# Layer-0 feed-forward moved to bf16 matmuls, with fp32 activations carried as three bf16 parts

A Trainium2 kernel in Tile, reviewed for correctness before it was run.

## The reference

~~~python
import numpy as np
import jax
import jax.numpy as jnp
def _softmax(x, axis=-1):
    return jax.nn.softmax(x, axis=axis)
def _gelu(x):
    return jax.nn.gelu(x, approximate=True)
def _silu(x):
    return jax.nn.silu(x)
def _sigmoid(x):
    return jax.nn.sigmoid(x)
def _layernorm(x, axis=-1, eps=1e-05):
    m = jnp.mean(x, axis=axis, keepdims=True)
    v = jnp.var(x, axis=axis, keepdims=True)
    return (x - m) / jnp.sqrt(v + eps)
def _scatter_add(tgt, idx, src, axis=0):
    return tgt.at[idx].add(src)
def _segment_sum(src, seg, n):
    return jax.ops.segment_sum(src, seg, n)
kernel_name = 'mk_seq_postln_d2_jaxref_r8_2a2c57'
def setup_inputs(seed: int=0):
    np.random.seed(seed)
    _w = jnp.asarray
    def _L0_attn_setup():
        import jax, jax.numpy as jnp
        import numpy as np
        B, S, H = (1, 256, 512)
        NH = 32
        Q_LORA, KV_LORA = (192, 64)
        QK_NOPE, QK_ROPE = (128, 64)
        Q_HEAD = QK_NOPE + QK_ROPE
        V_HEAD = 128
        key = jax.random.key(seed)
        ks = jax.random.split(key, 12)
        def lin(k, out_d, in_d):
            s = 1.0 / np.sqrt(in_d)
            return jax.random.uniform(k, (out_d, in_d), jnp.float32, -s, s)
        return {'hidden_size': jax.random.normal(ks[0], (B, S, H), jnp.float32), 'Wq_c': lin(ks[1], Q_LORA, H), 'bq_c': jnp.zeros((Q_LORA,), jnp.float32), 'Wq_up': lin(ks[2], NH * Q_HEAD, Q_LORA), 'bq_up': jnp.zeros((NH * Q_HEAD,), jnp.float32), 'Wkv_c': lin(ks[3], KV_LORA + QK_ROPE, H), 'bkv_c': jnp.zeros((KV_LORA + QK_ROPE,), jnp.float32), 'Wkv_up': lin(ks[4], NH * (QK_NOPE + V_HEAD), KV_LORA), 'bkv_up': jnp.zeros((NH * (QK_NOPE + V_HEAD),), jnp.float32), 'Wo': lin(ks[5], H, V_HEAD), 'bo': jnp.zeros((H,), jnp.float32)}
    _L0_attn_in = _L0_attn_setup()
    def _L0_ffn_setup():
        import jax, jax.numpy as jnp
        import numpy as np
        B, S, H, I = (4, 256, 512, 1376)
        def _dequant(wq, scale):
            return wq.astype(jnp.float32) * scale[:, None]
        key = jax.random.key(seed)
        ks = jax.random.split(key, 7)
        x = jax.random.normal(ks[0], (B, S, H), dtype=jnp.float32)
        gate_wq = jax.random.randint(ks[1], (I, H), -128, 128, dtype=jnp.int32)
        up_wq = jax.random.randint(ks[2], (I, H), -128, 128, dtype=jnp.int32)
        down_wq = jax.random.randint(ks[3], (H, I), -128, 128, dtype=jnp.int32)
        gate_scale = jax.random.uniform(ks[4], (I,), dtype=jnp.float32) * 0.01 + 0.0001
        up_scale = jax.random.uniform(ks[5], (I,), dtype=jnp.float32) * 0.01 + 0.0001
        down_scale = jax.random.uniform(ks[6], (H,), dtype=jnp.float32) * 0.01 + 0.0001
        return {'x': x, 'gate_wq': gate_wq, 'up_wq': up_wq, 'down_wq': down_wq, 'gate_scale': gate_scale, 'up_scale': up_scale, 'down_scale': down_scale}
    _L0_ffn_in = _L0_ffn_setup()
    def _L1_attn_setup():
        import jax, jax.numpy as jnp
        import numpy as np
        H = 32
        DN = 128
        DR = 64
        DV = 128
        DQ = DN + DR
        HID = 512
        NEG_INF = -1e+30
        key = jax.random.key(seed)
        k0, k1, k2, k3 = jax.random.split(key, 4)
        B, S = (4, 128)
        hidden_states = jax.random.normal(k0, (B, S, HID), dtype=jnp.float32)
        wq = jax.random.normal(k1, (HID, H * DQ), dtype=jnp.float32) * 0.02
        wkv = jax.random.normal(k2, (HID, H * (DN + DV) + DR), dtype=jnp.float32) * 0.02
        wo = jax.random.normal(k3, (H * DV, HID), dtype=jnp.float32) * 0.02
        return {'hidden_states': hidden_states, 'wq': wq, 'wkv': wkv, 'wo': wo}
    _L1_attn_in = _L1_attn_setup()
    def _L1_ffn_setup():
        import jax, jax.numpy as jnp
        import numpy as np
        import math
        E, DK, R = (8, 32, 16)
        SCALING = 16.0 / 16.0
        key = jax.random.key(seed)
        ks = jax.random.split(key, 7)
        Bt, S, Din, Dout = (4, 256, 512, 512)
        x = jax.random.normal(ks[0], (Bt, S, Din), jnp.float32)
        W = jax.random.normal(ks[1], (Dout, Din), jnp.float32) * 0.02
        b = jnp.zeros((Dout,), jnp.float32)
        Wq = jax.random.normal(ks[2], (E * DK, Din), jnp.float32) * 0.02
        Wk = jax.random.normal(ks[3], (E * DK, Din), jnp.float32) * 0.02
        A = jax.random.normal(ks[4], (E, R, Din), jnp.float32) * 0.02
        Bm = jax.random.normal(ks[5], (E, Dout, R), jnp.float32) * 0.02
        return {'x': x, 'W': W, 'b': b, 'Wq': Wq, 'Wk': Wk, 'A': A, 'Bm': Bm}
    _L1_ffn_in = _L1_ffn_setup()
    _d = {'L0_attn_hidden_size': _L0_attn_in['hidden_size'], 'L0_attn_Wq_c': _L0_attn_in['Wq_c'], 'L0_attn_bq_c': _L0_attn_in['bq_c'], 'L0_attn_Wq_up': _L0_attn_in['Wq_up'], 'L0_attn_bq_up': _L0_attn_in['bq_up'], 'L0_attn_Wkv_c': _L0_attn_in['Wkv_c'], 'L0_attn_bkv_c': _L0_attn_in['bkv_c'], 'L0_attn_Wkv_up': _L0_attn_in['Wkv_up'], 'L0_attn_bkv_up': _L0_attn_in['bkv_up'], 'L0_attn_Wo': _L0_attn_in['Wo'], 'L0_attn_bo': _L0_attn_in['bo'], 'L0_ffn_gate_wq': _L0_ffn_in['gate_wq'], 'L0_ffn_up_wq': _L0_ffn_in['up_wq'], 'L0_ffn_down_wq': _L0_ffn_in['down_wq'], 'L0_ffn_gate_scale': _L0_ffn_in['gate_scale'], 'L0_ffn_up_scale': _L0_ffn_in['up_scale'], 'L0_ffn_down_scale': _L0_ffn_in['down_scale'], 'L1_attn_wq': _L1_attn_in['wq'], 'L1_attn_wkv': _L1_attn_in['wkv'], 'L1_attn_wo': _L1_attn_in['wo'], 'L1_ffn_W': _L1_ffn_in['W'], 'L1_ffn_b': _L1_ffn_in['b'], 'L1_ffn_Wq': _L1_ffn_in['Wq'], 'L1_ffn_Wk': _L1_ffn_in['Wk'], 'L1_ffn_A': _L1_ffn_in['A'], 'L1_ffn_Bm': _L1_ffn_in['Bm']}
    _x0 = _d['L0_attn_hidden_size']
    _d['L0_attn_hidden_size'] = jax.random.normal(jax.random.fold_in(jax.random.key(seed), 1), (4, 256, 512), dtype=_x0.dtype)
    del _x0
    return _d
def reference(L0_attn_hidden_size, L0_attn_Wq_c, L0_attn_bq_c, L0_attn_Wq_up, L0_attn_bq_up, L0_attn_Wkv_c, L0_attn_bkv_c, L0_attn_Wkv_up, L0_attn_bkv_up, L0_attn_Wo, L0_attn_bo, L0_ffn_gate_wq, L0_ffn_up_wq, L0_ffn_down_wq, L0_ffn_gate_scale, L0_ffn_up_scale, L0_ffn_down_scale, L1_attn_wq, L1_attn_wkv, L1_attn_wo, L1_ffn_W, L1_ffn_b, L1_ffn_Wq, L1_ffn_Wk, L1_ffn_A, L1_ffn_Bm):
    def _L0_attn_ref(hidden_size, Wq_c, bq_c, Wq_up, bq_up, Wkv_c, bkv_c, Wkv_up, bkv_up, Wo, bo):
        import jax, jax.numpy as jnp
        import numpy as np
        B, S, H = (1, 256, 512)
        NH = 32
        Q_LORA, KV_LORA = (192, 64)
        QK_NOPE, QK_ROPE = (128, 64)
        Q_HEAD = QK_NOPE + QK_ROPE
        V_HEAD = 128
        b, s, _ = hidden_size.shape
        q_c = hidden_size @ Wq_c.T + bq_c
        q = (q_c @ Wq_up.T + bq_up).reshape(b, s, NH, Q_HEAD).transpose(0, 2, 1, 3)
        kv = hidden_size @ Wkv_c.T + bkv_c
        kv_nope, kv_rope = (kv[..., :KV_LORA], kv[..., KV_LORA:])
        kvu = (kv_nope @ Wkv_up.T + bkv_up).reshape(b, s, NH, QK_NOPE + V_HEAD).transpose(0, 2, 1, 3)
        k_nope, v = (kvu[..., :QK_NOPE], kvu[..., QK_NOPE:])
        k_rope = jnp.broadcast_to(kv_rope[:, None, :, :], (b, NH, s, QK_ROPE))
        k = jnp.concatenate([k_nope, k_rope], axis=-1)
        scores = jnp.einsum('bhqd,bhkd->bhqk', q, k) / np.sqrt(Q_HEAD)
        attn = jax.nn.softmax(scores, axis=-1)
        o = jnp.einsum('bhqk,bhkv->bhqv', attn, v)
        out = jnp.einsum('bhsv,Hv->bsH', o, Wo) + bo
        return out
    def _L0_ffn_ref(x, gate_wq, up_wq, down_wq, gate_scale, up_scale, down_scale):
        import jax, jax.numpy as jnp
        import numpy as np
        B, S, H, I = (4, 256, 512, 1376)
        def _dequant(wq, scale):
            return wq.astype(jnp.float32) * scale[:, None]
        gate_w = _dequant(gate_wq, gate_scale)
        up_w = _dequant(up_wq, up_scale)
        down_w = _dequant(down_wq, down_scale)
        gate = jax.nn.silu(jnp.einsum('bsh,ih->bsi', x, gate_w))
        up = jnp.einsum('bsh,ih->bsi', x, up_w)
        intermediate = gate * up
        return jnp.einsum('bsi,hi->bsh', intermediate, down_w)
    def _L1_attn_ref(hidden_states, wq, wkv, wo):
        import jax, jax.numpy as jnp
        import numpy as np
        H = 32
        DN = 128
        DR = 64
        DV = 128
        DQ = DN + DR
        HID = 512
        NEG_INF = -1e+30
        B, S, D = hidden_states.shape
        q = jnp.einsum('bsd,de->bse', hidden_states, wq).reshape(B, S, H, DQ)
        kv = jnp.einsum('bsd,de->bse', hidden_states, wkv)
        k = kv[..., :H * DN].reshape(B, S, H, DN)
        v = kv[..., H * DN:H * (DN + DV)].reshape(B, S, H, DV)
        scale = DQ ** (-0.5)
        scores = jnp.einsum('bqhd,bkhd->bhqk', q[..., :DN], k) * scale
        causal = jnp.tril(jnp.ones((S, S), dtype=bool))
        scores = jnp.where(causal[None, None], scores, NEG_INF)
        probs = jax.nn.softmax(scores, axis=-1)
        attn = jnp.einsum('bhqk,bkhd->bqhd', probs, v).reshape(B, S, H * DV)
        return jnp.einsum('bse,ed->bsd', attn, wo)
    def _L1_ffn_ref(x, W, b, Wq, Wk, A, Bm):
        import jax, jax.numpy as jnp
        import numpy as np
        import math
        E, DK, R = (8, 32, 16)
        SCALING = 16.0 / 16.0
        Bt, S, Din = x.shape
        result = jnp.einsum('bsi,oi->bso', x, W) + b
        q = jnp.einsum('bsi,ni->bsn', x, Wq).reshape(Bt, S, E, DK)
        k = jnp.einsum('bsi,ni->bsn', x, Wk).reshape(Bt, S, E, DK)
        scores = jnp.einsum('bsed,bsed->bse', q, k) / math.sqrt(DK)
        w = jax.nn.softmax(scores, axis=-1)
        h = jnp.einsum('bsi,eri->bser', x, A)
        combined = jnp.einsum('bse,bser,eor->bso', w, h, Bm) * SCALING
        return result + combined
    x = L0_attn_hidden_size
    x = _layernorm(x + _L0_attn_ref(x, L0_attn_Wq_c, L0_attn_bq_c, L0_attn_Wq_up, L0_attn_bq_up, L0_attn_Wkv_c, L0_attn_bkv_c, L0_attn_Wkv_up, L0_attn_bkv_up, L0_attn_Wo, L0_attn_bo), axis=-1)
    x = _layernorm(x + _L0_ffn_ref(x, L0_ffn_gate_wq, L0_ffn_up_wq, L0_ffn_down_wq, L0_ffn_gate_scale, L0_ffn_up_scale, L0_ffn_down_scale), axis=-1)
    x = _layernorm(x + _L1_attn_ref(x, L1_attn_wq, L1_attn_wkv, L1_attn_wo), axis=-1)
    x = _layernorm(x + _L1_ffn_ref(x, L1_ffn_W, L1_ffn_b, L1_ffn_Wq, L1_ffn_Wk, L1_ffn_A, L1_ffn_Bm), axis=-1)
    return x
_drawn_inputs = setup_inputs
def setup_inputs(seed=0):
    import zlib
    import numpy as np
    out = dict(_drawn_inputs(seed))
    spreads = {'L0_attn_bq_c': (0.0, 0.8),
     'L0_attn_bq_up': (0.0, 0.8),
     'L0_attn_bkv_c': (0.0, 0.1),
     'L0_attn_bkv_up': (0.0, 0.1),
     'L0_attn_bo': (0.0, 0.1),
     'L1_ffn_b': (0.0, 0.1)}
    factors = {'L1_attn_wq': 4.038,
     'L1_ffn_Wq': 8.0,
     'L1_ffn_Wk': 8.0,
     'L1_ffn_A': 4.771,
     'L1_ffn_Bm': 4.776}
    for name, (base, spread) in spreads.items():
        noise = np.random.default_rng([zlib.crc32(name.encode()), seed]).standard_normal(out[name].shape)
        drawn = base * np.exp(spread * noise) if base else spread * noise
        out[name] = jnp.asarray(drawn.astype(out[name].dtype))
    for name, factor in factors.items():
        out[name] = (out[name] * factor).astype(out[name].dtype)
    return out
~~~

## The kernel before

This version passed the check below.

~~~python
import math
from contextlib import ExitStack
import concourse.bass as bass
import concourse.tile as tile
from concourse import mybir
from concourse._compat import with_exitstack
from concourse.masks import make_identity
F32 = mybir.dt.float32
I32 = mybir.dt.int32
AF = mybir.ActivationFunctionType
ALU = mybir.AluOpType
AX = mybir.AxisListType
PSUM = bass.MemoryType.PSUM
P = 128
B, S, D = 4, 256, 512
N = B * S
NT = N // P
DC = D // P
NH = 32
GH = 4
NG = NH // GH
DN, DR, DV = 128, 64, 128
RQ, RKV = 192, 64
RQ2 = RQ // 2
I = 1376
IW = [min(P, I - c) for c in range(0, I, P)]
NI = len(IW)
E, DK, R = 8, 32, 16
EPS = 1e-5
NEG = -1e30
QSCALE = 1.0 / math.sqrt(DN + DR)
@with_exitstack
def tile_decoder2(ctx: ExitStack, tc: tile.TileContext, a: dict, out: bass.AP):
    nc = tc.nc
    const = ctx.enter_context(tc.tile_pool(name="const", bufs=1))
    wts = ctx.enter_context(tc.tile_pool(name="wts", bufs=2))
    small = ctx.enter_context(tc.tile_pool(name="small", bufs=4))
    ps = ctx.enter_context(tc.tile_pool(name="ps", bufs=2, space=PSUM))
    def bank(tag, shape=(P, 512)):
        return ps.tile(list(shape), F32, tag=tag, name=f"ps_{tag}")
    def wload(tag, shape, src):
        t = wts.tile(shape, F32, tag=tag, name=f"w_{tag}")
        nc.sync.dma_start(out=t, in_=src)
        return t
    def mm(o, pairs):
        for i, (l, r) in enumerate(pairs):
            nc.tensor.matmul(o, l, r, start=(i == 0), stop=(i == len(pairs) - 1))
    ident = const.tile([P, P], F32, name="ident")
    make_identity(nc, ident)
    mask = const.tile([P, 2, P], F32, name="mask")
    nc.gpsimd.memset(mask, 0.0)
    nc.gpsimd.affine_select(
        out=mask, in_=mask, pattern=[[0, 2], [-1, P]], compare_op=ALU.is_ge,
        fill=NEG, base=0, channel_multiplier=1,
    )
    x = const.tile([P, NT, D], F32, name="x")
    xT = const.tile([P, DC, N], F32, name="xT")
    rows = const.tile([P, 3, D], F32, name="rows")
    gsc = const.tile([P, NI], F32, name="gsc")
    usc = const.tile([P, NI], F32, name="usc")
    def layernorm(t, transposed=True):
        xt = x[:, t, :]
        st = small.tile([P, 6], F32, name="st")
        nc.vector.bn_stats(st, xt)
        mv = small.tile([P, 2], F32, name="mv")
        nc.vector.bn_aggr(mv, st)
        ve = small.tile([P, 1], F32, name="ve")
        nc.vector.tensor_scalar(ve, mv[:, 1:2], EPS, None, ALU.add)
        sd = small.tile([P, 1], F32, name="sd")
        nc.scalar.activation(sd, ve, AF.Sqrt)
        rs = small.tile([P, 1], F32, name="rs")
        nc.vector.reciprocal(rs, sd)
        nc.vector.tensor_scalar(xt, xt, mv[:, 0:1], rs, ALU.subtract, ALU.mult)
        if transposed:
            tp = bank("t", (P, DC, P))
            for d in range(DC):
                nc.tensor.transpose(tp[:, d, :], x[:, t, d * P:(d + 1) * P], ident)
            nc.vector.tensor_copy(xT[:, :, t * P:(t + 1) * P], tp)
    def drive(units, scores, softmax, transposes, output):
        pending = None
        for h in range(NH):
            todo = units(h + 1)
            n = -(-len(todo) // (2 * B))
            for b in range(B):
                sc = scores(h, b)
                for u in todo[2 * b * n:(2 * b + 1) * n]:
                    u()
                if pending:
                    pT = transposes(*pending)
                for u in todo[(2 * b + 1) * n:(2 * b + 2) * n]:
                    u()
                if pending:
                    output(pending[0], pending[1], pT)
                pending = (h, b, softmax(sc))
        output(pending[0], pending[1], transposes(*pending))
    with tc.tile_pool(name="l0", bufs=1) as l0, tc.tile_pool(name="l0b", bufs=2) as l0b:
        wqc = l0.tile([P, DC, RQ], F32, name="wqc")
        nc.sync.dma_start(out=wqc, in_=a["wqc"])
        for c in range(DC):
            nc.sync.dma_start(out=xT[:, c, :], in_=a["xT"][:, c, :])
        wkvc = l0.tile([P, DC, RKV + 2 * DR], F32, name="wkvc")
        nc.sync.dma_start(out=wkvc, in_=a["wkvc"])
        cb = l0.tile([P, 4], F32, name="cb")
        nc.sync.dma_start(out=cb[:RQ2, 0:2], in_=a["bqc"])
        nc.sync.dma_start(out=cb[:RKV, 2:3], in_=a["bkvc"][:RKV])
        nc.sync.dma_start(out=cb[:, 3:4], in_=a["bkvc"][RKV:])
        def load_q0(g):
            t = wts.tile([RQ2 + 1, 2, GH * (DN + DR)], F32, tag="wa", name="wq0")
            nc.sync.dma_start(out=t[:RQ2, 0, :], in_=a["wqu0"][g])
            nc.sync.dma_start(out=t[:, 1, :], in_=a["wqu1"][g])
            return t
        def load_k0(g):
            return wload("wb", [RKV + 1, GH * DN], a["wku"][g])
        def load_v0(g):
            return wload("wc", [RKV + 1, GH * DV], a["wvu"][g])
        wq, wk, wv = {0: load_q0(0)}, {0: load_k0(0)}, {0: load_v0(0)}
        nc.sync.dma_start(out=x, in_=a["x"])
        nc.sync.dma_start(out=rows, in_=a["rows"])
        wv[1] = load_v0(1)
        nc.sync.dma_start(out=gsc, in_=a["gsc"])
        nc.sync.dma_start(out=usc, in_=a["usc"])
        wo0 = l0.tile([P, D], F32, name="wo0")
        nc.sync.dma_start(out=wo0, in_=a["wo0"])
        qcT = l0.tile([RQ2 + 1, 2, N], F32, name="qcT")
        cT = l0.tile([RKV + 1, N], F32, name="cT")
        krT = l0.tile([P, N], F32, name="krT")
        nc.vector.memset(qcT[RQ2:RQ2 + 1, 1, :], 1.0)
        nc.vector.memset(cT[RKV:RKV + 1, :], 1.0)
        for hf in range(2):
            cols = bass.ts(hf, 512)
            for m in range(2):
                pj = bank("p")
                mm(pj[:RQ2], [(wqc[:, c, m * RQ2:(m + 1) * RQ2], xT[:, c, cols]) for c in range(DC)])
                nc.vector.tensor_scalar(qcT[:RQ2, m, cols], pj[:RQ2], cb[:RQ2, m:m + 1], None, ALU.add)
            pj = bank("p")
            mm(pj[:RKV], [(wkvc[:, c, :RKV], xT[:, c, cols]) for c in range(DC)])
            nc.vector.tensor_scalar(cT[:RKV, cols], pj[:RKV], cb[:RKV, 2:3], None, ALU.add)
            pj = bank("p")
            mm(pj, [(wkvc[:, c, RKV:], xT[:, c, cols]) for c in range(DC)])
            nc.vector.tensor_scalar(krT[:, cols], pj, cb[:, 3:4], None, ALU.add)
        for t in range(NT):
            nc.gpsimd.tensor_tensor(x[:, t, :], x[:, t, :], rows[:, 0, :], ALU.add)
        oacc = l0.tile([P, N], F32, name="oacc")
        qn, kn, qr, v = {}, {}, {}, {}
        def units0(h):
            if h >= NH:
                return []
            g, hh = divmod(h, GH)
            qn[h] = l0b.tile([P, N], F32, tag="qn", name=f"qn{h}")
            kn[h] = l0b.tile([P, N], F32, tag="kn", name=f"kn{h}")
            if hh == 1 and g < NG - 2:
                wv[g + 2] = load_v0(g + 2)
            if hh == 1 and g < NG - 1:
                wq[g + 1], wk[g + 1] = load_q0(g + 1), load_k0(g + 1)
            def q_unit(dst, c0, hf):
                cols = bass.ts(hf, 512)
                pj = bank("p")
                mm(pj, [
                    (wq[g][:RQ2, 0, c0:c0 + P], qcT[:RQ2, 0, cols]),
                    (wq[g][:, 1, c0:c0 + P], qcT[:, 1, cols]),
                ])
                nc.scalar.activation(dst[:, cols], pj, AF.Copy, scale=QSCALE)
            def k_unit(hf):
                cols = bass.ts(hf, 512)
                pj = bank("p")
                mm(pj, [(wk[g][:, hh * DN:(hh + 1) * DN], cT[:, cols])])
                nc.vector.tensor_copy(kn[h][:, cols], pj)
            todo = [lambda hf=hf: q_unit(qn[h], hh * DN, hf) for hf in range(2)]
            todo += [lambda hf=hf: k_unit(hf) for hf in range(2)]
            if h % 2 == 0:
                qr[h // 2] = l0b.tile([P, N], F32, tag="qr", name=f"qr{h}")
                c0 = GH * DN + hh * DR
                todo += [lambda hf=hf: q_unit(qr[h // 2], c0, hf) for hf in range(2)]
            return todo
        def v_units0(g, ts_):
            if g >= NG:
                return []
            if g not in v:
                v[g] = l0b.tile([P, NT, GH * DV], F32, tag="v", name=f"v{g}")
            def unit(t):
                pj = bank("p")
                mm(pj, [(cT[:, t * P:(t + 1) * P], wv[g])])
                nc.scalar.copy(v[g][:, t, :], pj)
            return [lambda t=t: unit(t) for t in ts_]
        def all_units0(nxt):
            g, hh = divmod(nxt - 1, GH)
            return units0(nxt) + v_units0(g + 1, range(2 * hh, 2 * hh + 2))
        def scores0(h, b):
            g, r0 = h // GH, (h % 2) * DR
            sc = bank("s", (P, 2, S))
            keys = bass.ts(b, S)
            for qt in range(2):
                qs = bass.ts(2 * b + qt, P)
                mm(sc[:, qt, :], [
                    (qn[h][:, qs], kn[h][:, keys]),
                    (qr[h // 2][r0:r0 + DR, qs], krT[r0:r0 + DR, keys]),
                ])
            nmx = small.tile([P, 2], F32, name="nmx")
            nc.vector.tensor_reduce(nmx, sc, AX.X, ALU.max, negate=True)
            pr = l0b.tile([P, 2, S], F32, tag="pr", name="pr", bufs=3)
            sm = small.tile([P, 2], F32, name="sm")
            for qt in range(2):
                nc.scalar.activation(
                    pr[:, qt, :], sc[:, qt, :], AF.Exp, bias=nmx[:, qt:qt + 1],
                    accum_out=sm[:, qt:qt + 1],
                )
            return pr, sm
        def softmax0(sc):
            pr, sm = sc
            rc = small.tile([P, 2], F32, name="rc")
            nc.vector.reciprocal(rc, sm)
            for qt in range(2):
                nc.vector.tensor_scalar(pr[:, qt, :], pr[:, qt, :], rc[:, qt:qt + 1], None, ALU.mult)
            return pr
        def transposes0(h, b, pr):
            tp = bank("t", (P, 2, S))
            for kt in range(2):
                for qt in range(2):
                    nc.tensor.transpose(
                        tp[:, kt, qt * P:(qt + 1) * P], pr[:, qt, kt * P:(kt + 1) * P], ident
                    )
            pT = l0b.tile([P, 2, S], F32, tag="pT", name="pT")
            nc.vector.tensor_copy(pT, tp)
            return pT
        def output0(h, b, pT):
            g, hh = divmod(h, GH)
            po = bank("o", (P, S))
            mm(po, [(v[g][:, 2 * b + kt, hh * DV:(hh + 1) * DV], pT[:, kt, :]) for kt in range(2)])
            acc = oacc[:, b * S:(b + 1) * S]
            if h == 0:
                nc.vector.tensor_copy(acc, po)
            else:
                nc.vector.tensor_tensor(acc, po, acc, ALU.add)
        for u in units0(0) + v_units0(0, range(NT)):
            u()
        drive(all_units0, scores0, softmax0, transposes0, output0)
        for t in range(NT):
            pj = bank("p")
            mm(pj, [(oacc[:, t * P:(t + 1) * P], wo0)])
            nc.vector.tensor_tensor(x[:, t, :], pj, x[:, t, :], ALU.add)
            layernorm(t)
    def load1(tag, name, g):
        return wload(tag, [P, GH, GH * DN], a[name][g])
    with tc.tile_pool(name="f0", bufs=1) as f0, tc.tile_pool(name="f0b", bufs=2) as f0b:
        wd = f0.tile([P, NI, D], F32, name="wd")
        hT = [f0.tile([P, N], F32, tag=f"hT{c}", name=f"hT{c}") for c in range(NI)]
        def load_int(dst, src, w, name, shape):
            wi = f0b.tile(shape, I32, tag="wi" + name, name="wi" + name)
            nc.sync.dma_start(out=wi[:w], in_=src)
            nc.gpsimd.tensor_copy(dst, wi[:w])
        def load_gu(c):
            w, got = IW[c], []
            for name in ("wg", "wu"):
                wf = f0b.tile([P, DC, w], F32, tag=name, name=name)
                src = a[name][:, c * DC * P:c * DC * P + DC * w].rearrange("p (d i) -> p d i", d=DC)
                load_int(wf, src, P, name, [P, DC, w])
                got.append(wf)
            return got
        ahead = load_gu(0)
        for c, w in enumerate(IW):
            wg, wu = ahead
            if c + 1 < NI:
                ahead = load_gu(c + 1)
            load_int(wd[:w, c, :], a["wd"][c * P:c * P + w, :], w, "wd", [P, D])
            for hf in range(2):
                cols = bass.ts(hf, 512)
                pg = bank("p")
                mm(pg[:w], [(wg[:, d, :], xT[:, d, cols]) for d in range(DC)])
                pu = bank("s")
                mm(pu[:w], [(wu[:, d, :], xT[:, d, cols]) for d in range(DC)])
                sg = f0b.tile([P, 512], F32, name="sg")
                nc.scalar.activation(sg[:w], pg[:w], AF.Silu, scale=gsc[:w, c:c + 1])
                nc.vector.scalar_tensor_tensor(
                    hT[c][:w, cols], pu[:w], usc[:w, c:c + 1], sg[:w], ALU.mult, ALU.mult
                )
        wq = {0: load1("wa", "wq1", 0)}
        wk = {0: load1("wb", "wk1", 0)}
        wv = {0: load1("wc", "wv1", 0), 1: load1("wc", "wv1", 1)}
        wo = {}
        for t in range(NT):
            po = bank("o")
            mm(po, [(hT[c][:w, t * P:(t + 1) * P], wd[:w, c, :]) for c, w in enumerate(IW)])
            y = f0b.tile([P, D], F32, name="y")
            nc.vector.tensor_tensor(y, po, rows[:, 1, :], ALU.mult)
            nc.gpsimd.tensor_tensor(x[:, t, :], x[:, t, :], y, ALU.add)
            layernorm(t)
    with tc.tile_pool(name="l1", bufs=2) as l1:
        qn, kn, v, att = {}, {}, {}, {}
        def units1(h):
            if h >= NH:
                return []
            g, hh = divmod(h, GH)
            qn[h] = l1.tile([P, N], F32, tag="qn", name=f"qn{h}")
            kn[h] = l1.tile([P, N], F32, tag="kn", name=f"kn{h}")
            if hh == 1:
                if g < NG - 2:
                    wv[g + 2] = load1("wc", "wv1", g + 2)
                if g < NG - 1:
                    wq[g + 1], wk[g + 1] = load1("wa", "wq1", g + 1), load1("wb", "wk1", g + 1)
                wo[g] = load1("wd", "wo1", g)
            def proj(w, hf):
                cols = bass.ts(hf, 512)
                pj = bank("p")
                mm(pj, [(w[:, d, hh * DN:(hh + 1) * DN], xT[:, d, cols]) for d in range(DC)])
                return pj, cols
            def q_unit(hf):
                pj, cols = proj(wq[g], hf)
                nc.scalar.activation(qn[h][:, cols], pj, AF.Copy, scale=QSCALE)
            def k_unit(hf):
                pj, cols = proj(wk[g], hf)
                nc.vector.tensor_copy(kn[h][:, cols], pj)
            return [lambda hf=hf, f=f: f(hf) for f in (q_unit, k_unit) for hf in range(2)]
        def v_units1(g, ts_):
            if g >= NG:
                return []
            if g not in v:
                v[g] = l1.tile([P, NT, GH * DV], F32, tag="v", name=f"v{g}")
            def unit(t):
                pj = bank("p")
                mm(pj, [(xT[:, d, t * P:(t + 1) * P], wv[g][:, d, :]) for d in range(DC)])
                nc.scalar.copy(v[g][:, t, :], pj)
            return [lambda t=t: unit(t) for t in ts_]
        def o_unit(g, t):
            pj = bank("p")
            mm(pj, [(att[g][:, j, t * P:(t + 1) * P], wo[g][:, j, :]) for j in range(GH)])
            nc.vector.tensor_tensor(x[:, t, :], pj, x[:, t, :], ALU.add)
        def all_units1(nxt):
            g, hh = divmod(nxt - 1, GH)
            ts_ = range(2 * hh, 2 * hh + 2)
            todo = units1(nxt) + v_units1(g + 1, ts_)
            if g > 0:
                todo += [lambda t=t: o_unit(g - 1, t) for t in ts_]
            return todo
        def scores1(h, b):
            sc = bank("s", (P, 3, P))
            q0, q1 = bass.ts(2 * b, P), bass.ts(2 * b + 1, P)
            mm(sc[:, 0, :], [(qn[h][:, q0], kn[h][:, q0])])
            mm(sc[:, 1:3, :], [(qn[h][:, q1], kn[h][:, b * S:(b + 1) * S])])
            diag = sc[:, 0:3:2, :]
            nc.vector.tensor_tensor(diag, diag, mask, ALU.add)
            nmx = small.tile([P, 2], F32, name="nmx")
            parts = (slice(0, 1), slice(1, 3))
            for qt, pt in enumerate(parts):
                nc.vector.tensor_reduce(nmx[:, qt:qt + 1], sc[:, pt, :], AX.XY, ALU.max, negate=True)
            pr = l1.tile([P, 3, P], F32, tag="pr", name="pr", bufs=3)
            sm = small.tile([P, 2], F32, name="sm")
            for qt, pt in enumerate(parts):
                nc.scalar.activation(
                    pr[:, pt, :], sc[:, pt, :], AF.Exp, bias=nmx[:, qt:qt + 1],
                    accum_out=sm[:, qt:qt + 1],
                )
            return pr, sm
        def softmax1(sc):
            pr, sm = sc
            rc = small.tile([P, 2], F32, name="rc")
            nc.vector.reciprocal(rc, sm)
            for qt, pt in enumerate((slice(0, 1), slice(1, 3))):
                nc.vector.tensor_scalar(pr[:, pt, :], pr[:, pt, :], rc[:, qt:qt + 1], None, ALU.mult)
            return pr
        def transposes1(h, b, pr):
            tp = bank("t", (P, 3, P))
            for j in range(3):
                nc.tensor.transpose(tp[:, j, :], pr[:, j, :], ident)
            pT = l1.tile([P, 3, P], F32, tag="pT", name="pT")
            nc.vector.tensor_copy(pT, tp)
            return pT
        def output1(h, b, pT):
            g, hh = divmod(h, GH)
            if g not in att:
                att[g] = l1.tile([P, GH, N], F32, tag="att", name=f"att{g}")
            hv = slice(hh * DV, (hh + 1) * DV)
            po = bank("o", (P, S))
            nc.tensor.matmul(po, v[g][:, 2 * b, hv], pT[:, 0:2, :], start=True, stop=False)
            nc.tensor.matmul(po[:, P:], v[g][:, 2 * b + 1, hv], pT[:, 2, :], start=False, stop=True)
            nc.scalar.copy(att[g][:, hh, b * S:(b + 1) * S], po)
        for u in units1(0) + v_units1(0, range(NT)):
            u()
        drive(all_units1, scores1, softmax1, transposes1, output1)
        wf = wload("wa", [P, DC, D], a["wf"])
        wqk = wload("wb", [P, DC, 2 * E * DK], a["wqk"])
        wA = wload("wc", [P, DC, E * R], a["wA"])
        wB = wload("wd", [P, D], a["wB"])
        for t in range(NT):
            o_unit(NG - 1, t)
            layernorm(t)
    with tc.tile_pool(name="f1", bufs=2) as f1:
        iscale = 1.0 / math.sqrt(DK)
        for t in range(NT):
            cols = bass.ts(t, P)
            xts = [xT[:, d, cols] for d in range(DC)]
            pqk = bank("p", (P, 2, E * DK))
            mm(pqk, [(xts[d], wqk[:, d, :]) for d in range(DC)])
            qs = f1.tile([P, E * DK], F32, name="qs")
            nc.scalar.copy(qs, pqk[:, 0, :])
            qk = f1.tile([P, E, DK], F32, name="qk")
            nc.vector.tensor_tensor(qk.rearrange("p e d -> p (e d)"), pqk[:, 1, :], qs, ALU.mult)
            se = small.tile([P, E], F32, name="se")
            nc.vector.tensor_reduce(se, qk, AX.X, ALU.add)
            nmx = small.tile([P, 1], F32, name="nmx1")
            nc.vector.tensor_reduce(nmx, se, AX.X, ALU.max, negate=True)
            nms = small.tile([P, 1], F32, name="nms")
            nc.vector.tensor_scalar(nms, nmx, iscale, None, ALU.mult)
            we = small.tile([P, E], F32, name="we")
            sm = small.tile([P, 1], F32, name="sm1")
            nc.scalar.activation(we, se, AF.Exp, bias=nms, scale=iscale, accum_out=sm)
            rc = small.tile([P, 1], F32, name="rc1")
            nc.vector.reciprocal(rc, sm)
            wn = small.tile([P, E], F32, name="wn")
            nc.vector.tensor_scalar(wn, we, rc, None, ALU.mult)
            ph = bank("s", (P, E, R))
            mm(ph, [(xts[d], wA[:, d, :]) for d in range(DC)])
            hw = f1.tile([P, E, R], F32, name="hw")
            nc.vector.tensor_tensor(hw, ph, wn.unsqueeze(2).to_broadcast([P, E, R]), ALU.mult)
            tp = bank("t", (P, P))
            nc.tensor.transpose(tp, hw.rearrange("p e r -> p (e r)"), ident)
            hwT = f1.tile([P, P], F32, name="hwT")
            nc.vector.tensor_copy(hwT, tp)
            po = bank("o")
            mm(po, [(xts[d], wf[:, d, :]) for d in range(DC)] + [(hwT, wB)])
            nc.gpsimd.tensor_tensor(x[:, t, :], x[:, t, :], rows[:, 2, :], ALU.add)
            nc.vector.tensor_tensor(x[:, t, :], po, x[:, t, :], ALU.add)
            layernorm(t, transposed=False)
            nc.sync.dma_start(out=out[t * P:(t + 1) * P, :], in_=x[:, t, :])
def _layouts(i):
    import numpy as np
    def chunks(w):
        return w.reshape(-1, P, w.shape[1]).transpose(1, 0, 2)
    def groups(w):
        return w.reshape(DC, P, NG, GH * DN).transpose(2, 1, 0, 3)
    def int_chunks(w):
        wt = chunks(w.T)
        return np.concatenate([wt[:, :, c * P:c * P + n].reshape(P, -1) for c, n in enumerate(IW)], axis=1)
    def columns(s):
        full = np.zeros((NI * P,), s.dtype)
        full[:I] = s
        return full.reshape(NI, P).T
    i = {k: np.asarray(v) for k, v in i.items()}
    x = i["L0_attn_hidden_size"].reshape(N, D)
    kvc = i["L0_attn_Wkv_c"]
    bkvc = i["L0_attn_bkv_c"]
    q = np.concatenate([i["L0_attn_Wq_up"], i["L0_attn_bq_up"][:, None]], axis=1)
    q = q.reshape(NG, GH, DN + DR, RQ + 1)
    q = np.concatenate(
        [q[:, :, :DN].reshape(NG, GH * DN, RQ + 1), q[:, :, DN:].reshape(NG, GH * DR, RQ + 1)], axis=1
    ).transpose(0, 2, 1)
    kv = np.concatenate([i["L0_attn_Wkv_up"], i["L0_attn_bkv_up"][:, None]], axis=1)
    kv = kv.reshape(NG, GH, DN + DV, RKV + 1).transpose(0, 3, 1, 2)
    wkv = i["L1_attn_wkv"]
    o = {
        "x": x.reshape(NT, P, D).transpose(1, 0, 2),
        "xT": chunks(x.T),
        "wqc": chunks(i["L0_attn_Wq_c"].T),
        "bqc": i["L0_attn_bq_c"].reshape(2, RQ2).T,
        "wkvc": chunks(np.concatenate([kvc, kvc[RKV:]], axis=0).T),
        "bkvc": np.concatenate([bkvc, bkvc[RKV:]])[:, None],
        "wqu0": q[:, :RQ2],
        "wqu1": q[:, RQ2:],
        "wku": kv[..., :DN].reshape(NG, RKV + 1, GH * DN),
        "wvu": kv[..., DN:].reshape(NG, RKV + 1, GH * DV),
        "wo0": i["L0_attn_Wo"].T,
        "rows": np.broadcast_to(
            np.stack([i["L0_attn_bo"], i["L0_ffn_down_scale"], i["L1_ffn_b"]]), (P, 3, D)
        ),
        "wg": int_chunks(i["L0_ffn_gate_wq"]),
        "wu": int_chunks(i["L0_ffn_up_wq"]),
        "wd": i["L0_ffn_down_wq"].T,
        "gsc": columns(i["L0_ffn_gate_scale"]),
        "usc": columns(i["L0_ffn_up_scale"]),
        "wq1": groups(i["L1_attn_wq"].reshape(D, NH, DN + DR)[:, :, :DN]),
        "wk1": groups(wkv[:, :NH * DN]),
        "wv1": groups(wkv[:, NH * DN:NH * (DN + DV)]),
        "wo1": i["L1_attn_wo"].reshape(NG, GH, DV, D).transpose(0, 2, 1, 3),
        "wf": chunks(i["L1_ffn_W"].T),
        "wqk": chunks(np.concatenate([i["L1_ffn_Wq"], i["L1_ffn_Wk"]], axis=0).T),
        "wA": chunks(i["L1_ffn_A"].reshape(E * R, D).T),
        "wB": i["L1_ffn_Bm"].transpose(0, 2, 1).reshape(E * R, D),
    }
    return {k: np.ascontiguousarray(v) for k, v in o.items()}
def kernel(**inputs):
    import concourse.bacc as bacc
    from concourse.bass_utils import run_bass_kernel_spmd
    nc = bacc.Bacc("TRN2", target_bir_lowering=False, num_devices=1)
    arrays, args = {}, {}
    for name, v in _layouts(inputs).items():
        arrays[f"in_{name}"] = v
        args[name] = nc.dram_tensor(
            f"in_{name}", v.shape, mybir.dt.from_np(v.dtype), kind="ExternalInput"
        ).ap()
    out = nc.dram_tensor("out_0", (N, D), F32, kind="ExternalOutput").ap()
    with tile.TileContext(nc) as tc:
        tile_decoder2(tc, args, out)
    r = run_bass_kernel_spmd(nc, [arrays], core_ids=[0])
    return r.results[0]["out_0"].reshape(B, S, D)
~~~

## The change

The layer-0 feed-forward multiplies fp32 activations by weights that are integers from -128 to 127, which bf16 holds exactly. The change stores those weights in bf16 and writes each fp32 activation as a sum of three bf16 parts, so every matmul runs on bf16 operands while the fp32 PSUM accumulation keeps near-fp32 accuracy. A helper `split3` produces the parts across the Scalar, Vector and GpSimd engines. It is applied to the transposed layernorm output (`x3`) and to the gated intermediate (`hT`).

~~~diff
--- before.py
+++ after.py
@@ -6,8 +6,9 @@
 from concourse._compat import with_exitstack
 from concourse.masks import make_identity
 F32 = mybir.dt.float32
 I32 = mybir.dt.int32
+BF16 = mybir.dt.bfloat16
 AF = mybir.ActivationFunctionType
 ALU = mybir.AluOpType
 AX = mybir.AxisListType
 PSUM = bass.MemoryType.PSUM
@@ -57,9 +58,14 @@
     xT = const.tile([P, DC, N], F32, name="xT")
     rows = const.tile([P, 3, D], F32, name="rows")
     gsc = const.tile([P, NI], F32, name="gsc")
     usc = const.tile([P, NI], F32, name="usc")
-    def layernorm(t, transposed=True):
+    def split3(parts, src, rest):
+        nc.scalar.copy(parts[0], src)
+        nc.vector.tensor_tensor(rest, src, parts[0], ALU.subtract)
+        nc.scalar.copy(parts[1], rest)
+        nc.gpsimd.tensor_tensor(parts[2], rest, parts[1], ALU.subtract)
+    def layernorm(t, transposed=True, split=None):
         xt = x[:, t, :]
         st = small.tile([P, 6], F32, name="st")
         nc.vector.bn_stats(st, xt)
         mv = small.tile([P, 2], F32, name="mv")
@@ -74,9 +80,12 @@
         if transposed:
             tp = bank("t", (P, DC, P))
             for d in range(DC):
                 nc.tensor.transpose(tp[:, d, :], x[:, t, d * P:(d + 1) * P], ident)
-            nc.vector.tensor_copy(xT[:, :, t * P:(t + 1) * P], tp)
+            if split is None:
+                nc.vector.tensor_copy(xT[:, :, t * P:(t + 1) * P], tp)
+            else:
+                split(t, tp)
     def drive(units, scores, softmax, transposes, output):
         pending = None
         for h in range(NH):
             todo = units(h + 1)
@@ -92,8 +101,13 @@
                 if pending:
                     output(pending[0], pending[1], pT)
                 pending = (h, b, softmax(sc))
         output(pending[0], pending[1], transposes(*pending))
+    xs = ctx.enter_context(tc.tile_pool(name="xs", bufs=1))
+    x3 = xs.tile([P, 3, DC, N], BF16, name="x3")
+    def split_x(t, tp):
+        rest = small.tile([P, DC, P], F32, name="xrest", bufs=2)
+        split3([x3[:, i, :, t * P:(t + 1) * P] for i in range(3)], tp, rest)
     with tc.tile_pool(name="l0", bufs=1) as l0, tc.tile_pool(name="l0b", bufs=2) as l0b:
         wqc = l0.tile([P, DC, RQ], F32, name="wqc")
         nc.sync.dma_start(out=wqc, in_=a["wqc"])
         for c in range(DC):
@@ -237,22 +251,22 @@
         for t in range(NT):
             pj = bank("p")
             mm(pj, [(oacc[:, t * P:(t + 1) * P], wo0)])
             nc.vector.tensor_tensor(x[:, t, :], pj, x[:, t, :], ALU.add)
-            layernorm(t)
+            layernorm(t, split=split_x)
     def load1(tag, name, g):
         return wload(tag, [P, GH, GH * DN], a[name][g])
     with tc.tile_pool(name="f0", bufs=1) as f0, tc.tile_pool(name="f0b", bufs=2) as f0b:
-        wd = f0.tile([P, NI, D], F32, name="wd")
-        hT = [f0.tile([P, N], F32, tag=f"hT{c}", name=f"hT{c}") for c in range(NI)]
+        wd = f0.tile([P, NI, D], BF16, name="wd")
+        hT = [f0.tile([P, 3, N], BF16, tag=f"hT{c}", name=f"hT{c}") for c in range(NI)]
         def load_int(dst, src, w, name, shape):
             wi = f0b.tile(shape, I32, tag="wi" + name, name="wi" + name)
             nc.sync.dma_start(out=wi[:w], in_=src)
             nc.gpsimd.tensor_copy(dst, wi[:w])
         def load_gu(c):
             w, got = IW[c], []
             for name in ("wg", "wu"):
-                wf = f0b.tile([P, DC, w], F32, tag=name, name=name)
+                wf = f0b.tile([P, DC, w], BF16, tag=name, name=name)
                 src = a[name][:, c * DC * P:c * DC * P + DC * w].rearrange("p (d i) -> p d i", d=DC)
                 load_int(wf, src, P, name, [P, DC, w])
                 got.append(wf)
             return got
@@ -264,23 +278,29 @@
             load_int(wd[:w, c, :], a["wd"][c * P:c * P + w, :], w, "wd", [P, D])
             for hf in range(2):
                 cols = bass.ts(hf, 512)
                 pg = bank("p")
-                mm(pg[:w], [(wg[:, d, :], xT[:, d, cols]) for d in range(DC)])
+                mm(pg[:w], [(wg[:, d, :], x3[:, i, d, cols]) for d in range(DC) for i in range(3)])
                 pu = bank("s")
-                mm(pu[:w], [(wu[:, d, :], xT[:, d, cols]) for d in range(DC)])
+                mm(pu[:w], [(wu[:, d, :], x3[:, i, d, cols]) for d in range(DC) for i in range(3)])
                 sg = f0b.tile([P, 512], F32, name="sg")
                 nc.scalar.activation(sg[:w], pg[:w], AF.Silu, scale=gsc[:w, c:c + 1])
+                h = f0b.tile([P, 512], F32, name="h")
                 nc.vector.scalar_tensor_tensor(
-                    hT[c][:w, cols], pu[:w], usc[:w, c:c + 1], sg[:w], ALU.mult, ALU.mult
+                    h[:w], pu[:w], usc[:w, c:c + 1], sg[:w], ALU.mult, ALU.mult
                 )
+                rest = f0b.tile([P, 512], F32, name="hrest")
+                split3([hT[c][:w, i, cols] for i in range(3)], h[:w], rest[:w])
         wq = {0: load1("wa", "wq1", 0)}
         wk = {0: load1("wb", "wk1", 0)}
         wv = {0: load1("wc", "wv1", 0), 1: load1("wc", "wv1", 1)}
         wo = {}
         for t in range(NT):
             po = bank("o")
-            mm(po, [(hT[c][:w, t * P:(t + 1) * P], wd[:w, c, :]) for c, w in enumerate(IW)])
+            mm(po, [
+                (hT[c][:w, i, t * P:(t + 1) * P], wd[:w, c, :])
+                for c, w in enumerate(IW) for i in range(3)
+            ])
             y = f0b.tile([P, D], F32, name="y")
             nc.vector.tensor_tensor(y, po, rows[:, 1, :], ALU.mult)
             nc.gpsimd.tensor_tensor(x[:, t, :], x[:, t, :], y, ALU.add)
             layernorm(t)
~~~

## The check

The check is the build for the chip, then a run in the instruction-level simulator with its race detector on. The run must end, and the outputs must be finite and agree with the reference within bounds. The ways it can end:

A. it passes
B. a data race: two accesses to the same memory (SBUF, PSUM or DRAM) that nothing orders, a PSUM bank conflict among them
C. a semaphore race: a wait that different increments can meet, or an increment or clear that is not ordered with a wait and can change what the wait sees
D. deadlock or hang: instructions wait on each other for ever, whether the build finds the cycle, the simulator stops, or the run times out
E. NaN or inf turns up in an output or on the way
F. wrong values: finite, but they differ from the reference by more than the check allows
G. a read of memory that was never written or still holds another tile's data, or an access out of bounds
H. the build refuses the kernel: no space, an operand or instruction that the hardware rules do not allow, or a check of the builder such as low-precision accumulation
I. the chip stops the program with an error

## The review, before the run

**SBUF space (least trusted).** Sizes below are bytes per partition, each tag counted as `bufs` slots of its largest tile.

Pools open for the whole kernel:
- `const`: `x` 16384, `xT` 16384, `rows` 6144, `mask` 1024, `ident` 512, `gsc` and `usc` about 128. Total 40576.
- `wts`: tags `wa` to `wd`, each 4·512·4 = 8192, two slots each. Total 65536.
- `small`: 14 tags of 32 bytes in four slots, 1792. The new `xrest` is 4·128·4 = 2048 in two slots, 4096.
- New `xs`: `x3 = xs.tile([P, 3, DC, N], BF16, ...)` is 3·4·1024·2 = 24576. It is entered on `ctx`, so it stays to the end.

The base rises from 107904 to 136576.

Attention 0:
- `l0` is 28704: `wqc` and `wkvc` 6144, `cb` 32, `wo0` 2048, `qcT` 8192, and `cT`, `krT`, `oacc` 12288.
- `l0b` is 67584: `qn`, `kn`, `qr` 24576, `v` 32768, `pr` 6144, `pT` 4096.
- Before: 204192. After: 232864.

Feed-forward 0:
- `wd` in bf16 shrinks from 22528 to 11264.
- Each `hT[c]` becomes `[P, 3, N]` in bf16, 6144 instead of 4096. Eleven of them take 67584 instead of 45056, because three bf16 parts cost six bytes where fp32 cost four.
- `f0b` is 32768: three int staging tags 12288, `wg` and `wu` 4096, and `sg`, `h`, `hrest`, `y` 16384.
- Before: 204160. After: 136576 + 78848 + 32768 = 248192.

Attention 1:
- `l1` is 89600: `qn` and `kn` 16384, `v` 32768, `att` 32768, `pr` 4608, `pT` 3072.
- Before: 197504. After: 226176.

The Trainium skill's SBUF page gives trn2 224 KiB (229376) of active memory per partition, about 208 KiB (212992) usable after the descriptor scratch. The old kernel fitted with about 8800 bytes to spare. All three phases now exceed the usable size, and feed-forward 0 is 18816 above even the active size.

Reuse after `l0` closes cannot help, since the feed-forward sum contains nothing from `l0`. Leaving out the `wd` tag of `wts`, first written only in attention 1, still gives 231808. Placing slots at first write does not close the gap either: `x3` and all `hT` are live through the gate/up loop, while the `const` and `wts` pools are open for the whole kernel and are counted with all their slots.

**PSUM.** Tags `p`, `s`, `t` and `o` with two slots each still fill eight banks. `split3` reads `tp` from Scalar and then Vector. The Vector subtract needs `parts[0]`, so the builder's dependency keeps the two reads of the bank apart. Safe.

**GpSimd operands.** `nc.gpsimd.tensor_tensor(parts[2], rest, parts[1], ...)` touches only SBUF. Safe.

**Ordering.** `x3` slices are written once per `t` and read by `split3` itself and in feed-forward 0. `xrest` and `hrest` rotate through two slots with tracked readers. No manual semaphores exist. Safe.

**Matmul groups.** Gate and up run 12 matmuls and down runs 33. `mm` starts on the first and stops on the last, both operands are bf16, and each group stays in one bank. Safe.

**Uninitialised reads.** The last chunk has w = 96, and every access to `wd`, `hT`, `h` and `rest` is cut to `[:w]`. `xT` is not refreshed after attention 0, but feed-forward 0 reads only `x3`, and its own `layernorm(t)` rewrites `xT` before attention 1. Safe.

**Numerics.** The integers are exact in bf16, and three parts of 8 significant bits cover fp32's 24. The error should stay near fp32 level. Safe.

Chances: A 4%, B 0.5%, C 0.5%, D 1%, E 0.5%, F 1%, G 0.5%, H 91.5%, I 0.5%.

Forecast: H.

## The result

The version was refused by the build.

~~~text
ValueError: Not enough space for pool "l0b" with 66 kb per partition, max_allocated=0 in MemoryType.SB. There was 46.3125 kb per partition left
  Pool allocated at kernel.py:110
  line 511, in kernel: tile_decoder2(tc, args, out)
~~~

## Why

The fault is SBUF space. The change adds memory that is held for the whole kernel, and the first phase that must share SBUF with it no longer fits.

**Lines at fault for the message.**
- `xs = ctx.enter_context(tc.tile_pool(name="xs", bufs=1))` with `x3 = xs.tile([P, 3, DC, N], BF16, name="x3")` takes 3·4·1024·2 = 24576 bytes, 24 KiB per partition. The pool is opened on `ctx` ahead of `l0` and never closes early.
- `rest = small.tile([P, DC, P], F32, name="xrest", bufs=2)` takes 2·2048 bytes, 4 KiB, also in a whole-kernel pool.

Together they add 28 KiB below `l0b`. The refused pool itself is unchanged: `qn`, `kn`, `qr` 24 KiB, `v` 32, `pr` 6, `pT` 4, which is the 66 kb of the message.

**The message.** 66 − 46.3125 leaves a shortfall of 19.6875 KiB. Take the 28 KiB back and 74.3125 KiB would be free, 8.3125 more than `l0b` needs. That agrees with the earlier version having passed.

A sum from the code gives almost the same figure. `const` 40576, `wts` 65536, `small` 15·128 + 4096, `xs` 24576 and `l0` 28704 make 165408. The 208 KiB that the Trainium skill's SBUF page calls usable is 212992, which leaves 47584. The tool says 47424. The match needs every `wts` tag at its largest size, `wd` included, although attention 0 never uses that tag. So the enclosing pools were charged in full.

**What else would not fit.** Closing `l0` (28.03 KiB) leaves 74.34 KiB for the feed-forward. There `f0` alone is 77 KiB: `hT` rose from 44 to 66, because three bf16 parts take six bytes per value, while `wd` fell from 22 to 11. `f0b` adds 32, up from 28. Attention 1 needs 87.5 KiB in the same space. These follow from the sizes; the build stopped at `l0b`.

**Lines with no part in it.** The bf16 `wg`, `wu` and `wd` tiles save space. The matmul lists and the four instructions of `split3` allocate nothing.

**Repair.** None is shown. Trimming `l0b` would only move the refusal to `f0`. One that fits by the arithmetic (not run):
- let attention 0 call `layernorm(t)` as before, so `x` is transposed into fp32 `xT`;
- drop `xs` and the `xrest` of `small`;
- run the feed-forward over the two 512-column halves in turn, splitting that half of `xT` into a half-size `x3` inside `f0`, with half-size `hT`.

Then 102.34 KiB are free. `f0` needs 12 + 33 + 11 = 56, `f0b` needs 32, and a two-slot remainder tile needs 4, in all 92. The feed-forward's closing `layernorm(t)` overwrites only columns of `xT` whose half is already done. The price is loading and converting the gate and up weights twice. By this arithmetic the overflow is gone, since the memory is no longer asked for.

**Not settled.** The last 160 bytes between the sum and the tool's figure are unexplained, as is `max_allocated=0`. Nothing shows whether the three-part arithmetic, the new PSUM reads or the ordering would have passed, since the simulator never ran.

## On a chip

The size of SBUF is the chip's own: the pools open in attention 0, with every slot charged, come to about 232992 bytes per partition (16384 of them the `wd` slots of `wts`, which that phase never uses), and the Trainium skill's SBUF page gives trn2 229376 active bytes, with about 212992 usable. The build refused the kernel, so no program reached a chip; the harm is that no valid placement of these pools exists when each is charged in full, as the build charged them.

## The review in hindsight

The forecast of H and its cause were right. The deciding step was summing every open pool phase by phase and charging `x3` to all of them: "It is entered on `ctx`, so it stays to the end." It put attention 0 at 232864 bytes against about 208 KiB usable, about 20000 over; the tool's shortfall is 20160.

Two small flaws remain. "14 tags of 32 bytes in four slots, 1792" miscounts: counted by their `name=`, `st`, `mv`, `ve`, `sd`, `rs`, `nmx`, `sm`, `rc`, `se`, `nmx1`, `nms`, `we`, `sm1`, `rc1` and `wn` are 15, or 1920 bytes.

The review also dwelt on feed-forward 0 as the worst phase and did not say which pool would be refused first. `l0b` is opened before `f0`, and the review's own attention 0 sum was already over the limit, so it could have named that pool.

## What to carry to other kernels

When a change adds a tile to a pool that lives for the whole kernel, add its bytes to every phase, including phases the change does not touch: here the refused pool was an unchanged one in attention 0. Splitting an fp32 value into three bf16 parts costs six bytes instead of four, so the narrower dtype makes the buffer larger. Sum the open pools per phase, each tag at its largest tile times its `bufs`, against the roughly 208 KiB per partition that is usable on trn2.
